# A change to a kernel

A Trainium2 kernel in raw Bass. Each change is traced through the code before it is run; then its result is given, and at the end why.

## The inputs

The reference program's inputs, by name, type and shape:

~~~text
L0_attn_x: float32 [2, 1024, 512]
L0_attn_w_qkv: float32 [768, 512]
L0_attn_b_qkv: float32 [768]
L0_attn_w_o: float32 [512, 512]
L0_attn_b_o: float32 [512]
L0_ffn_W: float32 [512, 512]
L0_ffn_lora_A: float32 [32, 512]
L0_ffn_lora_B: float32 [512, 32]
L0_ffn_magnitude: float32 [512]
L1_attn_w_qkv: float32 [768, 512]
L1_attn_b_qkv: float32 [768]
L1_attn_w_o: float32 [512, 256]
L1_attn_b_o: float32 [512]
L1_ffn_W_base: float32 [512, 512]
L1_ffn_b_base: float32 [512]
L1_ffn_W_router: float32 [8, 512]
L1_ffn_lora_A: float32 [8, 16, 512]
L1_ffn_lora_B: float32 [8, 512, 16]
~~~

## The kernel

This version passes the check below. Parts that the changes do not touch are left out, as marked.

~~~python
import itertools
from contextlib import ExitStack
import numpy as np
import concourse.bass as bass
from concourse import mybir
F32 = mybir.dt.float32
F32R = mybir.dt.float32r
BF16 = mybir.dt.bfloat16
U32 = mybir.dt.uint32
ALU = mybir.AluOpType
ACT = mybir.ActivationFunctionType
AX = mybir.AxisListType
P = 128
BATCH, SEQ, D = 2, 1024, 512
NT = SEQ // P
KC = D // P
HALF = 512
EPS = 1e-5
EXPERTS, RANK = 8, 16
ER = EXPERTS * RANK
NEG = -1e30
MOE_COLS = ER + EXPERTS + D
MOE_HALF = MOE_COLS // 2
BASE_FIRST = MOE_HALF - ER - EXPERTS
SHIFT_DELAY = 3
class Attention:
    def __init__(self, name, q_heads, kv_heads, dim, scale, row_tiles, rope, ahead, slack):
        self.name, self.dim, self.scale, self.rope = name, dim, scale, rope
# ... lines 29 to 37 left out
        self.qk_feats = self.q_feats + self.kv_feats
        self.feats = self.qk_feats + self.kv_feats
        self.heads = [(r, i) for r in range(row_tiles) for i in range(2)]
        self.qk_blocks = self.qk_feats // P
        self.part_rows = 3 * dim
# ... lines 43 to 97 left out
        self.slots = 3
        self.plan_products()
# ... lines 100 to 110 stand in the diff
        return self.products.index(product)
    def feature_order(self):
# ... lines 113 to 127 left out
        heads = [self.q_head(u, r, i) for u in range(self.units) for r, i in self.heads]
# ... lines 129 to 175 left out
A1 = Attention("std", 8, 8, 32, 1.0, 1, False, ahead=1.07, slack=12)
FFN_A, QKV0, WO0, FFN_B, MOE_A, QKV1, WO1, MOE_B = range(8)
LN_RANK = {FFN_A: 0, QKV0: 1, FFN_B: 2, MOE_A: 3, QKV1: 4, MOE_B: 5}
UPD_RANK = {FFN_A: 0, WO0: 1, FFN_B: 2, MOE_A: 3, WO1: 4, MOE_B: 5}
BIAS_RANK = {WO0: 0, MOE_A: 1, WO1: 2, MOE_B: 3}
MOE_RANK = {MOE_A: 0, MOE_B: 1}
CHAINS = [[FFN_A, QKV0], [WO0, FFN_B, MOE_A, QKV1], [WO1, MOE_B]]
ATT = {QKV0: A0, QKV1: A1}
# ... lines 184 to 190 stand in the diff
def plan_chain(chain):
    plain = [(st, t) for st in chain if st not in ATT for t in range(NT)]
# ... lines 193 to 199 stand in the diff
    elif chain[-1] in MOE_RANK:
        ticks.append(Tick())
    return ticks
TICKS = [plan_chain(c) for c in CHAINS]
TURNS = [it for ticks in TICKS for k in ticks for it in k.turns]
TURN_NO = {it: n for n, it in enumerate(TURNS)}
LN_NO = {it: n for n, it in enumerate([it for it in TURNS if it[0] in LN_RANK])}
LN_ITEMS = list(LN_NO)
def product_no(st, t):
    return UPD_RANK[st] * NT + t
class Signal:
    def __init__(self, nc, ctx, name, per_seq):
        self.sem = ctx.enter_context(nc.semaphore(name))
# ... lines 213 to 219 stand in the diff
            return ctx.enter_context(nc.sbuf_tensor(name, shape, dt))
        def signal(name, per_seq):
            return Signal(nc, ctx, name, per_seq)
# ... lines 223 to 226 left out
        features = sb("features", [P, KC * SEQ])
        xT = sb("xT", [P, 2, 2, KC, P], F32R)
        ops = sb("ops", [P, 20, SEQ], F32R)
        v_mem = sb("v_mem", [P, NT * 8 * 33])
        probs = sb("probs", [P, 6, 2, HALF])
        w_odd = sb("w_odd", [P, 2, KC * 768], F32R)
# ... lines 233 to 239 stand in the diff
        bx[MOE_B] = bx[MOE_A]
        identf = sb("identf", [P, P])
        causal = sb("causal", [P, HALF], BF16)
        unused = sb("unused", [P, 3, HALF], BF16)
        expert_no = sb("expert_no", [P, EXPERTS])
        minus_half = sb("minus_half", [P, 1])
# ... lines 246 to 252 stand in the diff
        route = sb("route", [P, 8])
        gate = sb("gate", [P, 2, EXPERTS])
# ... lines 255 to 262 left out
        work = probs.rearrange("p n c q -> p (n c q)")
        at = [0]
# ... lines 265 to 271 stand in the diff
        eff_mem = features[:, 0:KC * D]
        eff = eff_mem.rearrange("p (k n) -> p k n", k=KC)
        ones = features[:, 2600:2728]
# ... lines 275 to 282 stand in the diff
                   "O": [w_odd[:, 0, :], w_odd[:, 1, :]]}
        def weights(st, part):
            n = ATT[st].feats if st in ATT else MOE_COLS if st in MOE_RANK else D
            kc = 2 if st == WO1 else KC
# ... lines 287 to 289 left out
        def rope_set(n):
            prods = features[:, 2048 * n:2048 * (n + 1)].rearrange("p (n s) -> p n s", n=4)
# ... lines 292 to 297 stand in the diff
        def keys(a, u, i):
            first = 16384 + 1024 * (u // 2) if a is A0 else 12288 + 1024 * (2 * u + i)
            return ops_flat[:, first:first + 1024]
        def all_keys(a):
            return ops_flat[:, 16384:20480] if a is A0 else ops_flat[:, 12288:20480]
        def values(a):
            w = a.dim + 1
            return v_mem[:, 0:NT * 8 * w].rearrange("p (t h w) -> p t h w", t=NT, h=8)
        bank = ctx.enter_context(nc.psum_tensor("bank", [P, 8, 512], F32))
# ... lines 307 to 312 stand in the diff
        heads = bank[:, 6, :]
# ... lines 314 to 318 left out
        s_qkv_bias = ctx.enter_context(nc.semaphore("qkv_biases_loaded"))
# ... lines 320 to 326 left out
        keys_second_done = signal("second_keys_loaded", 32)
# ... lines 328 to 334 stand in the diff
        def chunks_before(st):
            return sum(chunks_of[:st])
        x_loaded = [signal(f"x_loaded{t}", 16) for t in range(NT)]
        x_stored = [signal(f"x_stored{t}", 16) for t in range(NT)]
# ... lines 339 to 344 stand in the diff
        xT_hi_ready = signal("xT_hi_ready", 8 * NT)
# ... lines 346 to 361 left out
        for st, a in ATT.items():
# ... lines 363 to 388 left out
        def turned_into(st, t, part):
# ... lines 390 to 400 stand in the diff
            m = rope_lanes[n]
            eng.wait_ge(s["read"].sem, s["read"].at(b, A0.product_no("qk", *ropes[n]) + 1))
            ops_of.tensor_tensor(prods[0:m, 0, :], prods[0:m, 0, :], prods[0:m, 3, :], ALU.subtract)
            ops_of.tensor_tensor(prods[0:m, 1, :], prods[0:m, 1, :], prods[0:m, 2, :], ALU.add).then_inc(s["turned"].sem, 1)
        def queries_count(u):
            return 32 if u == 0 else 64 * (u // 3) + (32 if u % 3 == 0 else 64)
        def normed(st, b, eng):
            eng.wait_ge(qs[st]["normed"].sem, qs[st]["normed"].at(b, ATT[st].chunks))
        block = ctx.enter_context(nc.Block())
        ropes = [(0, 0), (2, 0), (0, 1), (2, 1), (4, 0), (4, 1)]
        rope_lanes = [64, P, 64, P, P, P]
        @block.sync
        def _(sp):
# ... lines 414 to 428 left out
            def load_ones(st):
                a = ATT[st]
                sp.wait_ge(staged["ones"], 16)
                for r in range(a.row_tiles):
                    row, n = a.tile_rows * r + a.part_rows, all_keys(a).shape[1]
                    sp.dma_start(all_keys(a)[row:row + 2, :].bitcast(F32), scratch["ones"][:, 0:n]).then_inc(qs[st]["ones"].sem, 16)
            def load_biases():
# ... lines 436 to 442 stand in the diff
            def load_weights(b, st):
                name = {QKV0: "wqkv0", QKV1: "wqkv1", WO0: "wo0", WO1: "wo1", MOE_A: "base", MOE_B: "base"}.get(st, "dora")
                if name in staged:
                    sp.wait_ge(staged[name], 16)
# ... lines 447 to 468 left out
                sp.wait_ge(s["hi"].sem, s["hi"].at(b, n + 1))
# ... lines 470 to 473 left out
                sp.wait_ge(s["lo"].sem, s["lo"].at(b, n + 1))
# ... lines 475 to 498 left out
            def rotated_attention(b):
# ... lines 500 to 504 left out
                for u in range(a.units):
# ... lines 506 to 508 left out
                    if u + 3 < a.units:
                        sp.wait_ge(s["scored"].sem, s["scored"].at(b, (u + 1) * a.unit_events))
                        load_queries(b, u + 3, 0)
# ... lines 512 to 534 stand in the diff
                    load_shifts(b, QKV1, u, 1)
            def stage(name):
                sp.dma_start(scratch[name], W[name]).then_inc(staged[name], 16)
# ... lines 538 to 540 left out
            sp.wait_ge(s_eff["ready"], KC)
            sp.dma_start(scratch["dora"].rearrange("(k p) n -> p k n", p=P), eff).then_inc(s_scratch, 16)
            sp.wait_ge(s_scratch, 16)
            for b in range(BATCH):
# ... lines 545 to 556 left out
                rotated_attention(b)
# ... lines 558 to 564 stand in the diff
                standard_attention(b)
# ... lines 566 to 574 left out
        def _(pe):
# ... lines 576 to 585 left out
            def turn_x(b, st, t):
                n = TURN_NO[st, t]
                if st in WO_ATT:
                    if t == 0:
                        normed(QKV0 if st == WO0 else QKV1, b, pe)
                    src = features[:, t * D:(t + 1) * D]
                    kc = KC if st == WO0 else 2
# ... lines 593 to 599 stand in the diff
                last.then_inc(turned.sem, 1)
            def begin(b, st, t):
                n = product_no(st, t)
                pe.wait_ge(xT_ready.sem, xT_ready.at(b, TURN_NO[st, t] + 1))
# ... lines 604 to 619 left out
                pe.wait_ge(xT_ready.sem, xT_ready.at(b, TURN_NO[st, 4 * g + 3 if kind == "qk" else j] + 1))
# ... lines 621 to 625 left out
                    pe.wait_ge(s["read"].sem, s["read"].at(b, m - 2))
# ... lines 627 to 652 left out
                last.then_inc(s["product"].sem, 1)
# ... lines 654 to 658 left out
            def expert_half(b, st, t, first, between=None):
                n = begin(b, st, t) if first else product_no(st, t)
                if t == 0 and first:
                    pe.wait_ge(w_ready.sem, w_ready.at(b, chunks_before(st + 1)))
                cols = slice(0, MOE_HALF) if first else slice(MOE_HALF, MOE_COLS)
                last = three_passes(prod[n % 2][:, 1 if first else 0, 0:MOE_HALF], n, weights(st, 0)[:, :, cols],
                                    weights(st, 1)[:, :, cols], lora=not first, between=between)
                if first:
                    last.then_inc(hl_ready.sem, 1)
            def turn_hw(b, st, t):
                r = MOE_RANK[st] * NT + t
                pe.wait_ge(hw_ready.sem, hw_ready.at(b, r + 1))
                nc.tensor.transpose(hw_turns[r % 2], hw[r % 2], identf[:]).then_inc(hw_turned.sem, 1)
            def lora(b, st, t):
                n, r = product_no(st, t), MOE_RANK[st] * NT + t
                pe.wait_ge(hwT_ready.sem, hwT_ready.at(b, r + 1))
                mm(prod[n % 2][:, 1, MOE_HALF:MOE_HALF + BASE_FIRST], hwT[r % 2], wlora[:, 0:BASE_FIRST], start=True, stop=True)
                mm(prod[n % 2][:, 0, 0:MOE_HALF], hwT[r % 2], wlora[:, BASE_FIRST:], start=False, stop=True
                   ).then_inc(prod_ready.sem, 1)
            def ring_item(b, st, i):
                a, s = ATT[st], qs[st]
                kind, u, n = a.ring[i]
                dst = ring[i % 3]
                if i >= 3:
                    ring_free(b, st, i)
                elif i == 0:
                    pe.wait_ge(x_new.sem, x_new.at(b, product_no(FFN_A if st == QKV0 else MOE_A, NT)))
                if kind == "max":
                    t, kp, w, heads_in, diag = a.max_banks[n]
                    operands_ready(b, st, u, t)
                    for h, (r, hi) in enumerate(heads_in):
                        rows = a.score_rows(r, a.part_rows)
                        last = mm(dst[:, h * w:(h + 1) * w], queries(a, u)[rows, t // 4, hi, t % 4 * P:(t % 4 + 1) * P],
                                  keys(a, u, hi)[rows, HALF * kp:HALF * kp + w], start=True, stop=True)
                elif kind == "shift":
                    m = 8 * a.unit_heads
                    pe.wait_ge(s["shift"].sem, s["shift"].at(b, 2 * u + n + 1))
                    last = nc.tensor.transpose(dst[0:m, 0:P], shifts[:, n, 0:m].bitcast(F32), identf[:])
                else:
                    c = 2 * u + n
                    pe.wait_ge(s["raw"].sem, s["raw"].at(b, c + 1))
                    for j in range(4):
                        last = nc.tensor.transpose(dst[:, j * P:(j + 1) * P],
                                                   heads_raw[:, c % 2, j * P:(j + 1) * P], identf[:])
                last.then_inc(s["ring_full"].sem, 1)
            def operands_ready(b, st, u, t):
                a, s = ATT[st], qs[st]
                if a is A0:
# ... lines 707 to 709 left out
                    else:
                        if u == 0:
# ... lines 712 to 721 stand in the diff
                read, m = {"max": (s["max_done"], u * a.unit_max_ops + a.max_ops_to[n]), "shift": (s["shiftT"], 2 * u + n + 1),
                           "norm": (s["normed"], 2 * u + n + 1)}[kind]
                pe.wait_ge(read.sem, read.at(b, m))
# ... lines 725 to 730 stand in the diff
                    before = ticks[i - 1].product if i else None
                    if before is not None and before[0] not in MOE_RANK:
                        before = None
                    chunk = [0]
                    def lora_between():
# ... lines 736 to 762 stand in the diff
                ns = len(a.steps)
# ... lines 764 to 810 left out
                pe.wait_ge(s["read"].sem, s["read"].at(b, len(a.products)))
# ... lines 812 to 829 left out
        def _(dve):
            V = nc.vector
            def statistics(b, st, t):
# ... lines 833 to 838 left out
                else:
                    dve.wait_ge(x_new.sem, x_new.at(b, (LN_RANK[st] - 1) * NT + t + 1))
# ... lines 841 to 857 stand in the diff
                dve.wait_ge(xT_hi_ready.sem, xT_hi_ready.at(b, n + 1))
                V.tensor_tensor(turned_into(st, t, 1), turn[n % 2][:, 0:kc * P].rearrange("p (k c) -> p k c", k=kc),
                                turned_into(st, t, 0).bitcast(F32), ALU.subtract).then_inc(xT_ready.sem, 1)
            def epilogue(b, st, t):
                n = product_no(st, t)
                dve.wait_ge(prod_ready.sem, prod_ready.at(b, n + 1))
                if st in BIAS_RANK:
                    dve.wait_ge(x_biased.sem, x_biased.at(b, BIAS_RANK[st] * NT + t + 1))
                    if st in MOE_RANK:
                        first, rest = x[:, t, 0:BASE_FIRST], x[:, t, BASE_FIRST:]
                        dve.wait_ge(base_added.sem, base_added.at(b, MOE_RANK[st] * NT + t + 1))
                        V.scalar_tensor_tensor(first, prod[n % 2][:, 1, MOE_HALF:MOE_HALF + BASE_FIRST], 0.5, first,
                                               ALU.mult, ALU.add)
                        V.scalar_tensor_tensor(rest, prod[n % 2][:, 0, 0:MOE_HALF], 0.5, rest, ALU.mult, ALU.add
                                               ).then_inc(x_new.sem, 1)
                    else:
                        V.tensor_tensor(x[:, t, :], prod[n % 2][:, 0, :], x[:, t, :], ALU.add).then_inc(x_new.sem, 1)
                else:
                    V.tensor_tensor(x[:, t, :], prod[n % 2][:, 0, :], x[:, t, :], ALU.add
                                    ).then_inc(x_new.sem, 1)
            def routing(b, st, t):
# ... lines 879 to 881 left out
                V.max(top[:], logits).then_inc(route_top.sem, 1)
                dve.wait_ge(route_top.sem, route_top.at(b, r + 1))
                V.max_index(top_at[:], top[:], logits).then_inc(route_at.sem, 1)
                dve.wait_ge(x_biased.sem, x_biased.at(b, BIAS_RANK[st] * NT + t + 1))
                V.scalar_tensor_tensor(x[:, t, 0:BASE_FIRST], prod[n % 2][:, 1, ER + EXPERTS:MOE_HALF], 0.5,
                                       x[:, t, 0:BASE_FIRST], ALU.mult, ALU.add).then_inc(base_added.sem, 1)
# ... lines 888 to 900 stand in the diff
                wait(dve, hw_turned, b, r - 1)
                V.scalar_tensor_tensor(hw[r % 2].rearrange("p (e r) -> p e r", e=EXPERTS),
# ... lines 903 to 905 left out
            def heads_read(b, st, kind, j, g=0):
                a, s = ATT[st], qs[st]
                m = a.product_no(kind, j, g) if kind == "qk" else a.product_no(kind, j)
# ... lines 909 to 915 stand in the diff
                dve.wait_ge(s["product"].sem, s["product"].at(b, m + 1))
                if kind == "v":
                    n = a.kv_feats
                    into, bias = values(a)[:, j, :, 0:a.dim], bias_v[st][:, :]
                    if a.rope:
                        V.tensor_tensor(v_rest[:, j % 2, :], src[:, n:2 * n], bias, ALU.add).then_inc(s["rest"].sem, 1)
# ... lines 922 to 924 left out
                                    bias.rearrange("p (h d) -> p h d", h=8), ALU.add).then_inc(s["read"].sem, 1)
                elif a.rope:
# ... lines 927 to 930 left out
                        dve.wait_ge(s["lo"].sem, s["lo"].at(b, n - 1))
# ... lines 932 to 935 left out
                    for first, lanes in pieces:
                        for i, table in enumerate((cos, sin)):
                            last = V.scalar_tensor_tensor(prods[0:lanes.stop - lanes.start, first + i, :], src[lanes, :],
                                                          bias_qk0[lanes, j:j + 1], table[lanes, :], ALU.add, ALU.mult)
                    last.then_inc(s["read"].sem, 1)
# ... lines 941 to 986 stand in the diff
                src = ring[i % 3]
                dve.wait_ge(s["ring_full"].sem, s["ring_full"].at(b, i + 1))
                if kind == "max":
                    t, kp, w, heads_in, diag = a.max_banks[n]
                    masked = u * len(a.masked_ops) + sum(len(m[3]) for m in a.max_banks[:n] if m[4])
                    for h, head in enumerate(heads_in):
                        dst = maxes[:, u % 2, kp, a.heads.index(head), t:t + 1]
# ... lines 994 to 1006 left out
                elif kind == "shift":
# ... lines 1008 to 1011 left out
                    V.tensor_copy(shiftT[0:m, n, :], src[0:m, 0:P]).then_inc(s["shiftT"].sem, 1)
                else:
                    c = 2 * u + n
                    nh, d = a.unit_heads, a.dim
                    blocks = src.rearrange("p (g r) -> p g r", r=a.head_rows)
# ... lines 1017 to 1022 stand in the diff
                    dst = features[:, :].rearrange("p (t f) -> p t f", f=D)[
                        :, 4 * n:4 * n + 4, u * nh * d:(u + 1) * nh * d].rearrange("p t (h d) -> p t h d", h=nh)
                    V.tensor_tensor(dst, src.rearrange("p (t h r) -> p t h r", t=4, h=nh)[:, :, :, 0:d],
                                    inv_sum[:, 0:4 * nh].rearrange("p (t h) -> p t h", t=4).unsqueeze(3)
                                    .to_broadcast([P, 4, nh, d]), ALU.mult).then_inc(s["normed"].sem, 1)
# ... lines 1028 to 1049 left out
                V.tensor_tensor(eff[:, k, :], bank[:, k, :], eff[:, k, :], ALU.add).then_inc(s_eff["sum"], 1)
# ... lines 1051 to 1081 left out
        def _(act):
# ... lines 1083 to 1109 left out
            def rope_high(b, n):
                s = qs[QKV0]
                prods, hi, _ = rope_set(n % 2)
                act.wait_ge(s["turned"].sem, s["turned"].at(b, n + 1))
                if n >= 2:
                    act.wait_ge(rope_stored[n - 2].sem, rope_stored[n - 2].at(b, 96))
                m = rope_lanes[n]
# ... lines 1117 to 1142 stand in the diff
                        for p in before.heads:
                            if p[1:] in ropes and ropes.index(p[1:]) < 4:
# ... lines 1145 to 1181 left out
        def _(pool):
# ... lines 1183 to 1196 left out
            def split_chunk(b, st, k):
                n = chunks_before(st) + k + 1
                hi, lo = weights(st, 0)[:, k, :], weights(st, 1)[:, k, :]
                pool.wait_ge(w_hi_ready.sem, w_hi_ready.at(b, n))
                G.tensor_tensor(lo, lo.bitcast(F32), hi.bitcast(F32), ALU.subtract).then_inc(w_ready.sem, 1)
            def rstd_of(b, st, t):
# ... lines 1203 to 1211 stand in the diff
            def bias_x(b, st, t):
                if st not in BIAS_RANK:
                    return
                if st in LN_RANK:
                    pool.wait_ge(xn_ready.sem, xn_ready.at(b, LN_NO[st, t] + 1))
# ... lines 1217 to 1219 left out
            def v_ones(b, st):
                a, s = ATT[st], qs[st]
                pool.wait_ge(turned.sem, turned.at(b, TURN_NO[st, 0] + 1))
                G.memset(values(a)[:, :, :, a.dim:a.dim + 1], 1.0).then_inc(s["v_ones"].sem, 1)
            def rope_low(b, n):
                s = qs[QKV0]
                prods, hi, lo = rope_set(n % 2)
                pool.wait_ge(s["hi"].sem, s["hi"].at(b, n + 1))
                m = rope_lanes[n]
# ... lines 1229 to 1239 stand in the diff
                        if nb < BATCH and nst not in WO_ATT and 2 <= t < 2 + chunks_of[nst]:
                            split_chunk(nb, nst, t - 2)
                        if st in ATT and t == 0:
                            v_ones(b, st)
                        bias_x(b, st, t)
                    if att == QKV0 and i:
                        for p in ticks[i - 1].heads:
                            if p[1:] in ropes:
                                n = ropes.index(p[1:])
                                if n < 4:
                                    rope_low(b, n)
                                else:
                                    rope_sums(pool, G, b, n)
            def attention(b, st):
                a, s = ATT[st], qs[st]
                ns = len(a.steps)
                for g in range(a.units * ns):
# ... lines 1257 to 1286 left out
def kernel(**inputs):
# ... lines 1288 to 1294 left out
    b_qkv0, b_qkv1 = a["L0_attn_b_qkv"][A0.feature_order()], a["L1_attn_b_qkv"][A1.feature_order()]
    arrays = {
# ... lines 1297 to 1300 left out
        "wqkv0": a["L0_attn_w_qkv"].T[:, A0.feature_order()],
# ... lines 1302 to 1309 stand in the diff
    }
    arrays = {f"{n}_dram": np.ascontiguousarray(v) for n, v in arrays.items()}
    nc = bacc.Bacc("TRN2", target_bir_lowering=False, num_devices=1)
    w = {n[:-5]: nc.dram_tensor(n, v.shape, F32, kind="ExternalInput").ap() for n, v in arrays.items()}
# ... lines 1314 to 1321 stand in the diff
~~~

## The check

Each version is built for the chip and then run in the instruction-level simulator with its race detector on. The run must end, and the outputs must be finite and agree with the reference within bounds. A version can fail by a data race, a semaphore race, a deadlock, NaN or inf, wrong values, a read of memory that it has not written, or a refusal by the build. The simulator fills memory that was never written with NaN and refuses most reads of bytes that still belong to an earlier tile. The race detector takes semaphore waits and drains, with what follows from them, as order. Queue order serves between TensorE's matmuls and transposes, except in the row-tile case below; on another engine it does not order a compute instruction's write after an earlier compute instruction's read, whatever the distance. It also counts as data races, when nothing orders them, two engines on one PSUM bank and 32-partition quadrant, reads included; two matmuls from different row tiles of one tiling mode into one bank and quadrant; and two Pool instructions in which different Q7 cores both read or both write the same 16 partitions, the cores being counted from each operand's start partition. A wait on an engine's compute instruction covers its earlier compute instructions. Most reads of SBUF or PSUM bytes last written under another tensor's name are refused, padding included.

## Change 1, to the kernel above

~~~diff
--- before.py
+++ after.py
@@ -100,11 +100,12 @@
     def plan_products(self):
         first, second = [("v", t) for t in range(4)], [("v", t) for t in range(4, NT)]
         if self.rope:
-            order = [(0, 0), (1, 0), (2, 0), first, (0, 1), (1, 1), (2, 1), (3, 0), (4, 0), (3, 1), (4, 1), second]
-            self.begun = {8: 3, 9: 6, 10: 9, 11: 12}
+            order = [(0, 0), (1, 0), (2, 0), first, (0, 1), (1, 1), (2, 1), second, (3, 0), (4, 0), (3, 1), (4, 1)]
+            self.ring_in = {8: (1, 1, 2, 2), 9: (1, 1, 2, 2), 10: (2, 2, 2, 2), 11: (2, 2, 2, 2)}
         else:
             order = [(0, 0), (1, 0), first, (3, 0), (0, 1), (1, 1), (3, 1), second, (2, 1), (2, 0)]
-            self.begun = {5: 2, 6: 4, 7: 6, 8: 9, 9: 12}
+            self.ring_in = {5: (0, 0, 1, 1), 6: (1, 1, 1, 1), 8: (0, 0, 1, 1), 9: (1, 1, 2, 2)}
+        self.begun = {k: sum(sum(n) for m, n in self.ring_in.items() if m <= k) for k in self.ring_in}
         self.ticks = [item if isinstance(item, list) else [("qk", *item)] for item in order]
         self.products = [p for tick in self.ticks for p in tick]
     def product_no(self, *product):
@@ -184,7 +185,8 @@
 WO_ATT = {WO0: A0, WO1: A1}
 ATT_OF_CHAIN = {0: QKV0, 1: QKV1}
 HOME = {FFN_A: "E", QKV0: "O", WO0: "O", FFN_B: "E", MOE_A: "X", QKV1: "O", WO1: "E", MOE_B: "O"}
-STAT_SLOTS = 6
+STAT_SLOTS = 8
+XN_SLOTS = 6
 class Tick:
     def __init__(self, turns=(), product=None, heads=()):
         self.turns, self.product, self.heads = list(turns), product, list(heads)
@@ -193,7 +195,7 @@
     ticks = [Tick([it], plain[n - 1] if n else None) for n, it in enumerate(plain)] + [Tick([], plain[-1])]
     if chain[-1] in ATT:
         st, a = chain[-1], ATT[chain[-1]]
-        early = len(plain) - (3 if chain[-2] in MOE_RANK else 4)
+        early = len(plain) - 3
         ticks += [Tick([], None, p) for p in a.ticks]
         for t in range(NT):
             ticks[early + t].turns.append((st, t))
@@ -213,7 +215,7 @@
         self.per_seq = per_seq
     def at(self, b, n):
         return b * self.per_seq + n
-def build(nc, x_in, W, scratch, k_rows, q_rows, out):
+def build(nc, x_in, W, scratch, k_rows, q_rows, k1_rows, q1_rows, out):
     ctx = ExitStack()
     with ctx:
         def sb(name, shape, dt=F32):
@@ -233,7 +235,6 @@
         wlora = sb("wlora", [P, D])
         bias_qk0 = sb("bias_qk0", [P, 5])
         bias_qk1 = sb("bias_qk1", [P, 4])
-        bias_head1 = sb("bias_head1", [32, 16])
         bias_v = {QKV0: sb("bias_v0", [P, 128]), QKV1: sb("bias_v1", [P, 256])}
         v_rest = sb("v_rest", [P, 2, 128])
         bx = {WO0: sb("bo0", [P, D]), WO1: sb("bo1", [P, D]), MOE_A: sb("bbase", [P, D])}
@@ -246,7 +247,9 @@
         stats = sb("stats", [P, 2, 6])
         mv = sb("mv", [P, STAT_SLOTS, 2])
         var_eps = sb("var_eps", [P, STAT_SLOTS, 1])
+        minus_mean = sb("minus_mean", [P, STAT_SLOTS, 1])
         rstd = sb("rstd", [P, STAT_SLOTS, 1])
+        ln_bias = sb("ln_bias", [P, STAT_SLOTS, 1])
         top = sb("top", [P, 8])
         top_at = sb("top_at", [P, 8], U32)
         top_atf = sb("top_atf", [P, 2])
@@ -265,7 +268,7 @@
         def carve(n):
             at[0] += n
             return work[:, at[0] - n:at[0]]
-        xn = [carve(D) for _ in range(2)]
+        xn = [carve(D) for _ in range(XN_SLOTS)]
         cos_t = carve(SEQ)
         sin_t = heads_raw.rearrange("p n s -> p (n s)")
         assert at[0] <= 6144
@@ -275,8 +278,8 @@
         dora_a = features[0:32, 2728:3240]
         dora_b = features[0:32, 3240:3752]
         magnitude = heads_raw[:, 0, :]
-        dora_sq = work[:, 1024:3072].rearrange("p (k n) -> p k n", k=KC)
-        dora_norm, dora_inv, dora_scale = (work[:, 3072 + D * i:3072 + D * (i + 1)] for i in range(3))
+        dora_sq = v_mem[:, 0:KC * D].rearrange("p (k n) -> p k n", k=KC)
+        dora_norm, dora_inv, dora_scale = (work[:, 4096 + D * i:4096 + D * (i + 1)] for i in range(3))
         ops_flat = ops.rearrange("p n s -> p (n s)")
         regions = {"E": [ops_flat[:, 0:2048], ops_flat[:, 2048:4096]],
                    "X": [ops_flat[:, 4096:7168], ops_flat[:, 7168:10240]],
@@ -292,6 +295,8 @@
             hi, lo = (ops_flat[:, 2048 * n + 1024 * i:2048 * n + 1024 * (i + 1)].rearrange("p (m s) -> p m s", m=2)
                       for i in range(2))
             return prods, hi, lo
+        def high_low(n):
+            return (features[:, 1024 * (n % 4) + HALF * i:1024 * (n % 4) + HALF * (i + 1)].bitcast(F32R) for i in range(2))
         def queries(a, u):
             first = 10240 + 2048 * (u % 3) if a is A0 else 4096 + 2048 * u
             return ops_flat[:, first:first + 2048].rearrange("p (c i s) -> p c i s", c=2, i=2)
@@ -307,6 +312,7 @@
         turn = [bank[:, 0, :], bank[:, 1, :]]
         prod = [bank[:, 2:4, :], bank[:, 4:6, :]]
         qkv_banks = [bank[:, 6, :], bank[:, 3, :], bank[:, 2, :]]
+        numbers = bank[:, 7, 2 * P:2 * P + EXPERTS]
         hw_turns = [bank[:, 7, 0:P], bank[:, 7, P:2 * P]]
         scores = bank[:, 0:4, :]
         ring = [bank[:, 4, :], bank[:, 5, :], bank[:, 7, :]]
@@ -328,7 +334,10 @@
         queries_first = signal("first_queries_loaded", 32)
         queries_in = [signal(f"queries_loaded{n}", (160, 192, 128)[n]) for n in range(3)]
         rope_stored = [signal(f"rope_stored{n}", 96) for n in range(6)]
-        copied = {(j, g): signal(f"high_copied{j}_{g}", 16) for j in range(4) for g in range(2)}
+        blocks1 = [p[1:] for p in A1.products if p[0] == "qk"]
+        block_stored = [signal(f"std_block_stored{n}", 48) for n in range(8)]
+        std_keys = {(h, g): signal(f"std_keys_loaded{h}_{g}", 16) for h in range(2) for g in range(2)}
+        std_queries = {(u, g): signal(f"std_queries_loaded{u}_{g}", 16) for u in range(4) for g in range(2)}
         chunks_of = [2 if st == WO1 else KC for st in range(8)]
         w_hi_ready = signal("w_hi_ready", sum(chunks_of))
         w_ready = signal("w_ready", sum(chunks_of))
@@ -339,6 +348,9 @@
         ln_stat = signal("ln_stat", 6 * NT)
         ln_mv = signal("ln_mv", 6 * NT)
         ln_eps = signal("ln_eps", 6 * NT)
+        ln_minus = signal("ln_minus", 6 * NT)
+        ln_scaled = signal("ln_scaled", 6 * NT)
+        numbers_ready = signal("numbers_ready", 2)
         ln_rstd = signal("ln_rstd", 6 * NT)
         xn_ready = signal("xn_ready", 6 * NT)
         turned = signal("turned", 8 * NT)
@@ -390,11 +402,6 @@
             if st in ATT:
                 return xT_group[st][t // 4][:, part, :, t % 4 * P:(t % 4 + 1) * P]
             return xT[:, product_no(st, t) % 2, part, 0:chunks_of[st], :]
-        def head_rows1(j, h, g):
-            u, i = divmod(4 * (j // 2) + h, 2)
-            if j % 2 == 0:
-                return (queries(A1, u)[32 * n:32 * (n + 1), g, i, :] for n in range(2))
-            return (keys(A1, u, i)[32 * n:32 * (n + 1), HALF * g:HALF * (g + 1)] for n in (0, 2))
         def rope_sums(eng, ops_of, b, n):
             s = qs[QKV0]
             prods, _, _ = rope_set(n % 2)
@@ -436,7 +443,7 @@
                 for dst, src in ((bx[WO0], W["bo0"]), (bx[WO1], W["bo1"]), (bx[MOE_A], W["bbase"])):
                     sp.dma_start(dst[:, :], src.partition_broadcast(P)).then_inc(s_w, 16)
                 sp.dma_start(wlora[:, :], W["lora_b"]).then_inc(s_w, 16)
-                for dst, src in ((bias_qk0, W["bias_qk0"]), (bias_qk1, W["bias_qk1"]), (bias_head1, W["bias_head1"]),
+                for dst, src in ((bias_qk0, W["bias_qk0"]), (bias_qk1, W["bias_qk1"]),
                                  (bias_v[QKV0], W["bias_v0"].partition_broadcast(P)),
                                  (bias_v[QKV1], W["bias_v1"].partition_broadcast(P))):
                     sp.dma_start(dst[:, :], src).then_inc(s_qkv_bias, 16)
@@ -512,23 +519,34 @@
                         load_queries(b, u + 3, 1)
                     if u in (3, 4):
                         load_weights(b, FFN_B if u == 3 else MOE_A)
-            def copy_high(b):
+            def standard_operands(b):
                 a, s = A1, qs[QKV1]
-                m = 0
-                for kind, j, *g in a.products:
-                    if kind == "v":
-                        continue
-                    m += 1
-                    sp.wait_ge(s["hi"].sem, s["hi"].at(b, m))
-                    cols = slice(HALF * g[0], HALF * (g[0] + 1))
-                    if j % 2 == 0:
-                        mem = ops_flat[:, 4096 + 2048 * j:4096 + 2048 * (j + 2)].bitcast(F32).rearrange(
-                            "p (u c m) -> p u c m", u=2, c=2)[:, :, g[0], :]
-                    else:
-                        mem = ops_flat[:, 12288 + 2048 * (j - 1):12288 + 2048 * (j + 1)].bitcast(F32).rearrange(
-                            "p (h s) -> p h s", h=4)[:, :, cols]
-                    to = 64 if j % 2 == 0 else 32
-                    sp.dma_start(mem[to:to + 32], mem[0:32]).then_inc(copied[j, g[0]].sem, 16)
+                for n, (j, g) in enumerate(blocks1):
+                    rows = (k1_rows if j % 2 else q1_rows)[4 * (j // 2):4 * (j // 2) + 4].rearrange(
+                        "h (p d) s -> p h d s", p=3)[:, :, :, HALF * g:HALF * (g + 1)]
+                    hi, lo = (m.bitcast(F32) for m in high_low(n))
+                    sp.wait_ge(s["hi"].sem, s["hi"].at(b, n + 1))
+                    sp.dma_start(rows[0], hi).then_inc(block_stored[n].sem, 16)
+                    sp.dma_start(rows[1 if j % 2 else 2], hi).then_inc(block_stored[n].sem, 16)
+                    sp.wait_ge(s["read"].sem, s["read"].at(b, a.product_no("qk", j, g) + 1))
+                    sp.dma_start(rows[2 if j % 2 else 1], lo).then_inc(block_stored[n].sem, 16)
+                    if n % 2 == 1:
+                        load_standard(b, n - 1)
+                        load_standard(b, n)
+            def load_standard(b, n):
+                j, g = blocks1[n]
+                half = slice(HALF * g, HALF * (g + 1))
+                sp.wait_ge(block_stored[n].sem, block_stored[n].at(b, 48))
+                if j % 2:
+                    first = 12288 + 4096 * (j // 2)
+                    dst = ops_flat[0:A1.part_rows, first:first + 4096].bitcast(F32).rearrange("p (h s) -> p h s", h=4)
+                    sp.dma_start(dst[:, :, half], k1_rows[4 * (j // 2):4 * (j // 2) + 4, :, half].rearrange("h p s -> p h s")
+                                 ).then_inc(std_keys[j // 2, g].sem, 16)
+                else:
+                    for u in (j, j + 1):
+                        sp.dma_start(queries(A1, u)[0:A1.part_rows, g, :, :].bitcast(F32),
+                                     q1_rows[2 * u:2 * u + 2, :, half].rearrange("h p s -> p h s")
+                                     ).then_inc(std_queries[u, g].sem, 16)
             def standard_attention(b):
                 for u in range(A1.units):
                     load_shifts(b, QKV1, u, 0)
@@ -558,7 +576,7 @@
                 after(b, WO0)
                 load_weights(b, QKV1)
                 load_ones(QKV1)
-                copy_high(b)
+                standard_operands(b)
                 after(b, QKV1)
                 load_weights(b, WO1)
                 load_weights(b, MOE_B)
@@ -593,7 +611,7 @@
                 else:
                     l = LN_NO[st, t]
                     pe.wait_ge(xn_ready.sem, xn_ready.at(b, l + 1))
-                    src, kc = xn[l % 2], KC
+                    src, kc = xn[l % XN_SLOTS], KC
                 wait(pe, xT_ready, b, n - 1)
                 for k in range(kc):
                     last = nc.tensor.transpose(turn[n % 2][:, k * P:(k + 1) * P], src[:, k * P:(k + 1) * P], identf[:])
@@ -712,10 +730,9 @@
                             pe.wait_ge(keys_second_done.sem, keys_second_done.at(b, 32))
                         pe.wait_ge(queries_in[u % 3].sem, queries_in[u % 3].at(b, queries_count(u)))
                 else:
-                    for j in (u // 2 * 2, u // 2 * 2 + 1):
-                        for g in range(1 + (t >= 4 or u > 0)):
-                            pe.wait_ge(s["read"].sem, s["read"].at(b, a.product_no("qk", j, g) + 1))
-                            pe.wait_ge(copied[j, g].sem, copied[j, g].at(b, 16))
+                    for g in range(1 + (t >= 4 or u > 0)):
+                        pe.wait_ge(std_keys[u // 2, g].sem, std_keys[u // 2, g].at(b, 16))
+                        pe.wait_ge(std_queries[u, g].sem, std_queries[u, g].at(b, 16))
             def ring_free(b, st, i):
                 a, s = ATT[st], qs[st]
                 kind, u, n = a.ring[i - 3]
@@ -725,6 +742,7 @@
             def chain(b, c):
                 ticks, att = TICKS[c], ATT_OF_CHAIN.get(c)
                 first_heads = len(ticks) - (len(ATT[att].ticks) if att else 0)
+                ring_no = [0]
                 for i, tick in enumerate(ticks):
                     for it in tick.turns:
                         turn_x(b, *it)
@@ -736,27 +754,25 @@
                         chunk[0] += 1
                         if chunk[0] == 2 and before is not None:
                             lora(b, *before)
-                    def turn_between():
+                    def heads_between():
                         chunk[0] += 1
                         if chunk[0] == 2 and before is not None:
-                            turn_hw(b, *before)
+                            lora(b, *before)
+                        for _ in range(in_chunk[chunk[0] - 1]):
+                            ring_item(b, att, ring_no[0])
+                            ring_no[0] += 1
+                    if before is not None:
+                        turn_hw(b, *before)
                     if tick.product is not None and tick.product[0] in MOE_RANK:
-                        expert_half(b, *tick.product, True)
-                        if before is not None:
-                            turn_hw(b, *before)
-                        expert_half(b, *tick.product, False, between=lora_between)
+                        expert_half(b, *tick.product, True, between=lora_between)
+                        expert_half(b, *tick.product, False)
                     elif tick.product is not None:
                         product(b, *tick.product)
                     elif tick.heads:
+                        in_chunk = ATT[att].ring_in.get(i - first_heads, (0, 0, 0, 0))
                         for p in tick.heads:
-                            heads_product(b, att, *p, between=turn_between)
-                        if before is not None:
-                            lora(b, *before)
-                        h = i - first_heads
-                        for n in range(ATT[att].begun.get(h - 1, 0), ATT[att].begun.get(h, 0)):
-                            ring_item(b, att, n)
+                            heads_product(b, att, *p, between=heads_between)
                     elif before is not None:
-                        turn_hw(b, *before)
                         lora(b, *before)
             def attention(b, st):
                 a, s = ATT[st], qs[st]
@@ -841,17 +857,11 @@
                 V.bn_stats(stats[:, i, :], x[:, t, :]).then_inc(ln_stat.sem, 1)
                 dve.wait_ge(ln_stat.sem, ln_stat.at(b, n + 1))
                 V.bn_aggr(mv[:, n % STAT_SLOTS, :], stats[:, i, :]).then_inc(ln_mv.sem, 1)
-            def normalise(b, st, t):
-                if st not in LN_RANK:
-                    return
-                n = LN_NO[st, t]
-                dve.wait_ge(ln_rstd.sem, ln_rstd.at(b, n + 1))
-                if n >= 2:
-                    dve.wait_ge(turned.sem, turned.at(b, TURN_NO[LN_ITEMS[n - 2]] + 1))
-                elif b > 0:
-                    dve.wait_ge(turned.sem, turned.at(b - 1, TURN_NO[LN_ITEMS[n - 2]] + 1))
-                V.tensor_scalar(xn[n % 2], x[:, t, :], mv[:, n % STAT_SLOTS, 0:1], rstd[:, n % STAT_SLOTS, :],
-                                ALU.subtract, ALU.mult).then_inc(xn_ready.sem, 1)
+                dve.wait_ge(ln_mv.sem, ln_mv.at(b, n + 1))
+                V.tensor_scalar(var_eps[:, n % STAT_SLOTS, :], mv[:, n % STAT_SLOTS, 1:2], EPS, None, ALU.add
+                                ).then_inc(ln_eps.sem, 1)
+                V.tensor_scalar(minus_mean[:, n % STAT_SLOTS, :], mv[:, n % STAT_SLOTS, 0:1], -1.0, None, ALU.mult
+                                ).then_inc(ln_minus.sem, 1)
             def turned_lo(b, st, t):
                 n = TURN_NO[st, t]
                 kc = chunks_of[st]
@@ -888,13 +898,14 @@
             def weigh(b, st, t):
                 n, r = product_no(st, t), MOE_RANK[st] * NT + t
                 dve.wait_ge(route_exp.sem, route_exp.at(b, 2 * (r + 1)))
+                dve.wait_ge(numbers_ready.sem, numbers_ready.at(b, MOE_RANK[st] + 1))
                 V.tensor_scalar(route[:, 1:2], route[:, 0:1], 1.0, 0.5, ALU.add, ALU.mult).then_inc(route_sum.sem, 1)
-                V.tensor_scalar(gate[:, 1, :], expert_no[:], top_atf[:, 1:2], route[:, 0:1], ALU.is_equal, ALU.mult
+                V.tensor_scalar(gate[:, 1, :], numbers, top_atf[:, 1:2], route[:, 0:1], ALU.is_equal, ALU.mult
                                 ).then_inc(route_second.sem, 1)
                 dve.wait_ge(route_sum.sem, route_sum.at(b, r + 1))
                 V.reciprocal(route[:, 2:3], route[:, 1:2]).then_inc(route_inv.sem, 1)
                 dve.wait_ge(route_second.sem, route_second.at(b, r + 1))
-                V.scalar_tensor_tensor(gate[:, 0, :], expert_no[:], top_atf[:, 0:1], gate[:, 1, :], ALU.is_equal, ALU.add
+                V.scalar_tensor_tensor(gate[:, 0, :], numbers, top_atf[:, 0:1], gate[:, 1, :], ALU.is_equal, ALU.add
                                        ).then_inc(gate_sum.sem, 1)
                 dve.wait_ge(route_inv.sem, route_inv.at(b, r + 1))
                 dve.wait_ge(gate_sum.sem, gate_sum.at(b, r + 1))
@@ -909,7 +920,7 @@
                 src = qkv_banks[m % 3]
                 if m == 0:
                     if b == 0:
-                        dve.wait_ge(s_qkv_bias, 16 * 5)
+                        dve.wait_ge(s_qkv_bias, 16 * 4)
                     if a.rope:
                         dve.wait_ge(tables_loaded.sem, tables_loaded.at(b, 32))
                         dve.wait_ge(s_scratch, 16)
@@ -941,46 +952,39 @@
                     if (j, g) in ropes and n < 4:
                         rope_sums(dve, V, b, n)
                 else:
-                    dve.wait_ge(s["hi"].sem, s["hi"].at(b, sum(p[0] == "qk" for p in a.products[:m + 1])))
-                    for h in range(4):
-                        hi, lo = head_rows1(j, h, g)
-                        last = V.scalar_tensor_tensor(lo, src[32 * h:32 * (h + 1), :], bias_head1[:, 4 * j + h:4 * j + h + 1],
-                                                      hi.bitcast(F32), ALU.add, ALU.subtract)
-                    last.then_inc(s["read"].sem, 1)
+                    n = blocks1.index((j, g))
+                    hi, lo = high_low(n)
+                    dve.wait_ge(s["hi"].sem, s["hi"].at(b, n + 1))
+                    V.scalar_tensor_tensor(lo, src, bias_qk1[:, j:j + 1], hi.bitcast(F32), ALU.add, ALU.subtract
+                                           ).then_inc(s["read"].sem, 1)
             def begin_chain(b, c):
                 ticks = TICKS[c]
-                for i in range(2):
-                    for it in ticks[i].turns:
+                for tick in ticks[0:3]:
+                    for it in tick.turns:
                         statistics(b, *it)
-                for it in ticks[0].turns:
-                    normalise(b, *it)
             def chain(b, c):
                 ticks, att = TICKS[c], ATT_OF_CHAIN.get(c)
                 first_heads = len(ticks) - (len(ATT[att].ticks) if att else 0)
-                for i in range(len(ticks) + 1):
-                    tick = ticks[i] if i < len(ticks) else Tick()
+                ring_no = 0
+                for i, tick in enumerate(ticks):
                     experts = tick.product is not None and tick.product[0] in MOE_RANK
-                    before = [ticks[i - n].product if 0 <= i - n < len(ticks) else None for n in (1, 2)]
-                    if before[1] is not None and before[1][0] in MOE_RANK:
-                        epilogue(b, *before[1])
-                    if before[0] is not None and before[0][0] not in MOE_RANK:
-                        epilogue(b, *before[0])
+                    before = ticks[i - 1].product if i else None
                     for it in tick.turns:
                         turned_lo(b, *it)
-                    for it in ticks[i + 2].turns if i + 2 < len(ticks) else ():
+                    if before is not None:
+                        epilogue(b, *before)
+                    for it in ticks[i + 3].turns if i + 3 < len(ticks) else ():
                         statistics(b, *it)
                     if experts:
                         routing(b, *tick.product)
-                    for it in ticks[i + 1].turns if i + 1 < len(ticks) else ():
-                        normalise(b, *it)
-                    if experts:
                         weigh(b, *tick.product)
                     if tick.heads:
+                        h = i - first_heads
+                        for _ in range(sum(ATT[att].ring_in.get(h, ()))):
+                            ring_read(b, att, ring_no)
+                            ring_no += 1
                         for p in tick.heads:
                             heads_read(b, att, *p)
-                        h = i - first_heads
-                        for n in range(ATT[att].begun.get(h - 1, 0), ATT[att].begun.get(h, 0)):
-                            ring_read(b, att, n)
             def ring_read(b, st, i):
                 a, s = ATT[st], qs[st]
                 kind, u, n = a.ring[i]
@@ -1017,6 +1021,9 @@
                     wait(dve, s["normed"], b, c)
                     if c == 0 and a.rope:
                         dve.wait_ge(s["lo"].sem, s["lo"].at(b, 6))
+                    elif c == 0:
+                        for stored in block_stored[4:]:
+                            dve.wait_ge(stored.sem, stored.at(b, 48))
                     V.reciprocal(inv_sum[:, 0:4 * nh].unsqueeze(2), blocks[:, :, d:d + 1]).then_inc(s["inv"].sem, 1)
                     dve.wait_ge(s["inv"].sem, s["inv"].at(b, c + 1))
                     width = a.q_feats
@@ -1117,26 +1124,47 @@
                 A.copy(hi[0:m], prods[0:m, 0:2, :]).then_inc(s["hi"].sem, 1)
             def heads_high(b, j, g):
                 a, s = A1, qs[QKV1]
-                m = a.product_no("qk", j, g)
+                m, n = a.product_no("qk", j, g), blocks1.index((j, g))
                 if m == 0 and b == 0:
-                    act.wait_ge(s_qkv_bias, 16 * 5)
+                    act.wait_ge(s_qkv_bias, 16 * 4)
                 act.wait_ge(s["product"].sem, s["product"].at(b, m + 1))
-                for h in range(4):
-                    hi, _ = head_rows1(j, h, g)
-                    last = A.activation(hi, qkv_banks[m % 3][32 * h:32 * (h + 1), :], ACT.Identity,
-                                        bias=bias_qk1[32 * h:32 * (h + 1), j:j + 1])
-                last.then_inc(s["hi"].sem, 1)
+                if n >= 4:
+                    act.wait_ge(block_stored[n - 4].sem, block_stored[n - 4].at(b, 48))
+                hi, _ = high_low(n)
+                A.activation(hi, qkv_banks[m % 3], ACT.Identity, bias=bias_qk1[:, j:j + 1]).then_inc(s["hi"].sem, 1)
+            def normalise(b, st, t):
+                if st not in LN_RANK:
+                    return
+                n = LN_NO[st, t]
+                i = n % STAT_SLOTS
+                act.wait_ge(ln_rstd.sem, ln_rstd.at(b, n + 1))
+                act.wait_ge(ln_minus.sem, ln_minus.at(b, n + 1))
+                A.mul(ln_bias[:, i, :], minus_mean[:, i, :], rstd[:, i, :]).then_inc(ln_scaled.sem, 1)
+                act.wait_ge(ln_scaled.sem, ln_scaled.at(b, n + 1))
+                if n >= XN_SLOTS:
+                    act.wait_ge(turned.sem, turned.at(b, TURN_NO[LN_ITEMS[n - XN_SLOTS]] + 1))
+                elif b > 0:
+                    act.wait_ge(turned.sem, turned.at(b - 1, TURN_NO[LN_ITEMS[n - XN_SLOTS]] + 1))
+                A.activation(xn[n % XN_SLOTS], x[:, t, :], ACT.Identity, bias=ln_bias[:, i, :], scale=rstd[:, i, :]
+                             ).then_inc(xn_ready.sem, 1)
             def chain(b, c):
                 ticks, att = TICKS[c], ATT_OF_CHAIN.get(c)
+                for tick in ticks[0:2]:
+                    for it in tick.turns:
+                        normalise(b, *it)
                 for i, tick in enumerate(ticks):
                     for st, t in tick.turns:
                         copy_turned(b, st, t)
+                        if t == 0 and st in WO_ATT:
+                            A.copy(numbers, expert_no[:]).then_inc(numbers_ready.sem, 1)
                         nb, nst = (b, st + 1) if st < MOE_B else (b + 1, FFN_A)
                         if nb < BATCH and nst not in WO_ATT and 2 <= t < 2 + chunks_of[nst]:
                             split_chunk(nb, nst, t - 2)
                     before = ticks[i - 1] if i else Tick()
                     if before.product is not None and before.product[0] in MOE_RANK:
                         copy_hw(b, *before.product)
+                    for it in ticks[i + 2].turns if i + 2 < len(ticks) else ():
+                        normalise(b, *it)
                     if tick.product is not None and tick.product[0] in MOE_RANK:
                         gate_exp(b, *tick.product)
                     if att == QKV0:
@@ -1203,9 +1231,6 @@
                 if st not in LN_RANK:
                     return
                 n = LN_NO[st, t]
-                pool.wait_ge(ln_mv.sem, ln_mv.at(b, n + 1))
-                G.tensor_scalar(var_eps[:, n % STAT_SLOTS, :], mv[:, n % STAT_SLOTS, 1:2], EPS, None, ALU.add
-                                ).then_inc(ln_eps.sem, 1)
                 pool.wait_ge(ln_eps.sem, ln_eps.at(b, n + 1))
                 G.tensor_tensor(rstd[:, n % STAT_SLOTS, :], var_eps[:, n % STAT_SLOTS, :], minus_half[:, :], ALU.pow
                                 ).then_inc(ln_rstd.sem, 1)
@@ -1229,11 +1254,11 @@
                 G.tensor_tensor(lo[0:m], prods[0:m, 0:2, :], hi[0:m].bitcast(F32), ALU.subtract).then_inc(s["lo"].sem, 1)
             def chain(b, c):
                 ticks, att = TICKS[c], ATT_OF_CHAIN.get(c)
-                for tick in ticks[0:2]:
+                for tick in ticks[0:3]:
                     for it in tick.turns:
                         rstd_of(b, *it)
                 for i, tick in enumerate(ticks):
-                    for it in ticks[i + 2].turns if i + 2 < len(ticks) else ():
+                    for it in ticks[i + 3].turns if i + 3 < len(ticks) else ():
                         rstd_of(b, *it)
                     for st, t in tick.turns:
                         nb, nst = (b, st + 1) if st < MOE_B else (b + 1, FFN_A)
@@ -1302,8 +1327,7 @@
         "bias_qk0": b_qkv0[:A0.qk_feats].reshape(-1, P).T, "bias_v0": b_qkv0[A0.qk_feats:],
         "wo0": a["L0_attn_w_o"].T[A0.output_order()], "bo0": a["L0_attn_b_o"],
         "wqkv1": a["L1_attn_w_qkv"].T[:, A1.feature_order()],
-        "bias_qk1": b_qkv1[:A1.qk_feats].reshape(-1, P).T, "bias_head1": b_qkv1[:A1.qk_feats].reshape(-1, 32).T,
-        "bias_v1": b_qkv1[A1.qk_feats:],
+        "bias_qk1": b_qkv1[:A1.qk_feats].reshape(-1, P).T, "bias_v1": b_qkv1[A1.qk_feats:],
         "wo1": a["L1_attn_w_o"].T, "bo1": a["L1_attn_b_o"],
         "base": np.concatenate([lora_a, a["L1_ffn_W_router"], a["L1_ffn_W_base"]], axis=0).T, "bbase": a["L1_ffn_b_base"],
         "lora_b": a["L1_ffn_lora_B"].transpose(0, 2, 1).reshape(ER, D),
@@ -1314,8 +1338,9 @@
     scratch = {n: nc.dram_tensor(f"staging_{n}", w[n].shape if n in w else (D, D), F32, kind="Internal").ap()
                for n in ("ones", "wqkv0", "wo0", "base", "wqkv1", "wo1", "dora")}
     out = nc.dram_tensor("out_dram", (BATCH, SEQ, D), F32, kind="ExternalOutput").ap()
-    rows = {n: nc.dram_tensor(f"{n}_dram", (heads, 48, SEQ), F32, kind="Internal").ap()
-            for n, heads in (("key_rows", 8), ("query_rows", 32))}
-    build(nc, w.pop("x"), w, scratch, rows["key_rows"], rows["query_rows"], out)
+    rows = [nc.dram_tensor(f"{n}_dram", shape, F32, kind="Internal").ap()
+            for n, shape in (("key_rows", (8, 48, SEQ)), ("query_rows", (32, 48, SEQ)),
+                             ("standard_key_rows", (8, 96, SEQ)), ("standard_query_rows", (8, 96, SEQ)))]
+    build(nc, w.pop("x"), w, scratch, *rows, out)
     r = run_bass_kernel_spmd(nc, [arrays], core_ids=[0])
     return r.results[0]["out_dram"]
~~~

### Trace

1. Diff in order.
- `plan_products`: A0 order puts `second` at tick 7. `ring_in` gives ring items per chunk, and `begun` is its running sum.
- `STAT_SLOTS` 8, `XN_SLOTS` 6, `early` always len-3.
- `bias_head1` dropped. `minus_mean` and `ln_bias` added.
- `xn` has six slots in `work` 0:3072, `cos_t` 3072:4096, `dora_sq` in `v_mem`, DoRA vectors at 4096:5632.
- `high_low` stages in `features`. `numbers` is bank 7, columns 256:264.
- Signals `block_stored`, `std_keys`, `std_queries`, `ln_minus`, `ln_scaled`, `numbers_ready`.
- SP: `copy_high` becomes a store to and load from DRAM rows.
- PE: `turn_hw` first, `lora` inside the first half, ring items inside head products.
- DVE: epilogues one tick late, statistics three ahead. ACT: `normalise` two ahead. Pool: `rstd_of` three ahead.
- Host: two DRAM row tensors.

2. Is `x` final when statistics read it? Chain 0: FFN_A t is a product at tick t+1 and `epilogue` runs at t+2. QKV0 t is in tick 5+t, with statistics at t+2, after the epilogue. Chain 1: plain has 24 items, MOE_A t is a product at 17+t with epilogue at 18+t. QKV1 t is in tick 21+t, with statistics at 18+t. Both are tight but in order. The last MOE_B epilogue falls in the appended `Tick()`, so dropping `len(ticks) + 1` loses nothing.

3. Statistic slots. Ticks 21 to 23 hold two items each. Statistics at DVE tick i cover tick i+3, after `turned_lo` of tick i. At most six items lie in between, fewer than eight. `turned_lo` follows `xT_hi_ready`, `turned`, `xn_ready` and `ln_rstd`, so Pool's read of `var_eps` and ACT's reads of `minus_mean` and `rstd` from eight items back are finished. `mv` readers are DVE ops, and the next `dve.wait_ge(ln_mv.sem, ...)` covers them. `ln_bias` is rewritten after `ln_scaled` of a later item, which covers the older activation.

4. `xn` slots. The second item of tick 23 is normalised at ACT tick 21 and waits for n-6, an item of tick 20, which PE has already turned. An item of tick 24 waits on tick 21 at ACT tick 22. No cycle. The `b-1` branch uses the negative index into `LN_ITEMS` correctly.

5. Does ACT's read of x[t] race with an update? `bias_x` waits on `xn_ready` for LN stages. A DVE epilogue waits on `prod_ready`, which follows the transpose of that xn. Closed.

6. Bank 7 is the sharp spot: DVE reads `numbers` while PE writes `hw_turns` and ACT reads them. Before weigh(r), DVE runs epilogue(r-1), waiting on `prod_ready`. That comes from `lora(r-1)`, which follows `turn_hw(r-1)` and waits on `hwT_ready`, ACT's read of the bank. `turn_hw(r)` waits on `hw_ready`, which follows both reads of `numbers`. For r = 0, DVE waits on `numbers_ready`.

7. ACT's write of `numbers` follows `copy_turned` of WO t=0, thus `turned`, and PE waited there for `normed` of every chunk, so ring bank 7 is idle. Ring item 2 of QKV1 overwrites `numbers` only after the last `weigh`, and WO1 t=0 rewrites them. The fp32 ScalarE write to PSUM is legal, and each Vector op has one PSUM tensor input.

8. Expert order. Lora(n-1) inside the first half of n touches prod[(n-1)%2], the half touches prod[n%2]: other banks. `hl_ready` needs lora(n-1), which needs `hwT_ready` from ACT tick i, before `gate_exp`. ACT's intervening `normalise` needs statistics from DVE tick i-1. No cycle.

9. Standard operands. A1 blocks are (0,0),(1,0),(3,0),(0,1),(1,1),(3,1),(2,1),(2,0). For n=0, rows[0] and rows[2] get hi and rows[1] gets lo: hi, lo, hi at partitions 0, 32, 64, matching the old queries. For n=1: hi, hi, lo, matching the old keys. Destinations 12288 + 4096(j//2) and `queries(A1, u)` match `keys` and `queries`. Each `block_stored` totals 48, each load signal 16.

10. Staging reuse. ACT waits for block_stored[n-4] at 48 before hi. DVE writes lo after `hi`, so it inherits that wait. The `norm` write into `features` waits on block_stored[4:]. Loads over the MOE_A weights (4096:10240) follow a QKV1 product's completion on PE, later than the weights' last matmul. Where `xT_group` lies is left out; query loads for u=2,3 follow the last block's read, later than the old direct writes.

11. Ring progress for A1. Ticks 5 and 6 issue items 0 to 5. By width these are t 0 to 3 (1+1+2+2 banks), needing blocks 0 and 1, loaded at n=1. Tick 8 needs blocks 3 and 4; n=5 loads the latter after the read of tick 6. PE reaches tick 8 without blocking these. DVE reads the ring before the product, and `ring_free` of i-3 is satisfiable.

12. Ring progress for A0. 28 items run over ticks 8 to 11, and u=0 with t>=4 is reached by tick 10. Ropes 0 to 3 end at tick 6. SP's order of second-half loads is left out; if they followed ropes 4 and 5 this would hang, but no printed line says so.

13. Could `in_chunk[chunk[0] - 1]` overrun for a v tick with four products? That depends on whether v products call `between`, which is left out.

14. Setup. `bias_qk0`, `bias_qk1` and two v biases make four DMAs, matching `16 * 4`. `dora_sq` is 2048 of 2112 `v_mem` columns; 5632 is below 6144. `cos_t` meets neither xn nor the DoRA vectors.

15. Weighing: every printed chain closes. The riskiest new access is the DVE read of `numbers` in bank 7, closed by the epilogue's wait on `prod_ready` and by `hw_ready`. What remains is in unseen lines: v products' `between` and A0's load order. The forecast is a pass.

Verdict before the run: it passes the check (chance of passing: 70 in 100).

### Result

The version deadlocked.

~~~text
DeadlockException: Deadlock detected!
simulate(): machine quiescent with 21 timeline(s) still parked — deadlock:
  core 0 I-10942: parked on SemWait { wait: SyncWait { sync_type: semaphore, id: 217, ant_name: Some("rot_ring_full"), wait_mode: sem_ge_imm, wait_value: Some(66), wait_reg: None }, receive_overhead_ns: 11 }
  core 0 I-1475: parked on SemWait { wait: SyncWait { sync_type: semaphore, id: 223, ant_name: Some("rot_exp_done"), wait_mode: sem_ge_imm, wait_value: Some(9), wait_reg: None }, receive_overhead_ns: 29 }
  core 0 I-15743: parked on SemWait { wait: SyncWait { sync_type: semaphore, id: 210, ant_name: Some("rot_roped"), wait_mode: sem_ge_imm, wait_value: Some(6), wait_reg: None }, receive_overhead_ns: 4 }
  core 0 I-167: parked on SemWait { wait: SyncWait { sync_type: semaphore, id: 211, ant_name: Some("rot_high_parts"), wait_mode: sem_ge_imm, wait_value: Some(6), wait_reg: None }, receive_overhead_ns: 0 }
  core 0 I-18192: parked on SemWait { wait: SyncWait { sync_type: semaphore, id: 211, ant_name: Some("rot_high_parts"), wait_mode: sem_ge_imm, wait_value: Some(6), wait_reg: None }, receive_overhead_ns: 35 }
[cut]
~~~

## Trying a fix

In the printed part of a cut message, one wait wants `rot_roped` at 6, as `rope_high(b, 5)` does through `s["turned"]`, and two want `rot_high_parts` at 6, which follows it. `ropes[5]` is `(4, 1)`. Pool alone makes ropes 4 and 5, in `chain`, from `ticks[i - 1].heads`. The change puts `second` at head tick 7, so `(4, 1)` moves from tick 10 to 11, the last. Pool's `i` ends there, so it never looks back at tick 11, and `rope_sums(pool, G, b, 5)` is never issued. The waits on `rot_exp_done` and `rot_ring_full` are likely held up behind ACT. Pool needs one empty tick more. Swapping blocks would part `(3, 1)` from its partner. ACT's look-back is sound: it takes ropes below 4, ending at tick 6.

~~~diff
--- before.py
+++ after.py
@@ -1258,5 +1258,5 @@
                     for it in tick.turns:
                         rstd_of(b, *it)
-                for i, tick in enumerate(ticks):
+                for i, tick in enumerate(ticks + [Tick()]):
                     for it in ticks[i + 3].turns if i + 3 < len(ticks) else ():
                         rstd_of(b, *it)
~~~

The empty tick has no turns, the look-ahead is guarded, and `ticks[i - 1]` is the last real tick, so Pool issues the sixth sum once DVE has read `(4, 1)`. That read needs no later Pool work, so no cycle arises; chains without rotated heads issue nothing more. The remaining risk is a fault in the standard operands, the second batch or left-out lines, which the first run never reached. Chance of passing: 77 in 100.

The patched version passed the check.

The run confirms that the missing sixth sum was what stopped the first run, and that nothing behind it fails the check; the patched version was not run on a chip. It cures the fault and gives up no part of the change: the empty tick adds the skipped sums, and no wait besides theirs. That a swap "would part `(3, 1)` from its partner" is a guess at left-out lines, given without a likely.

## Why change 1 failed

A wait can pass only if every increment that it counts is issued. Before the change the trailing `second` tick gave Pool its last look back, and so protected rope 5. DVE could not stand in, as it makes sums only under `n < 4`. A chip would hang too (not run); the Trainium skill's "Debugging Trainium Hangs" lists unsatisfiable semaphore waits as a usual cause.

The trace in hindsight. Step 12 fell short: it followed ropes 0 to 3 to tick 6 and weighed ropes 4 and 5 only as a question of SP's load order, assuming that their sums are still issued. Step 1 had recorded `second` at tick 7 without asking which consumers run one tick behind their product.

The printed Pool loop, with its `ticks[i - 1].heads`, could have been run through its last trip. Step 2 even checked this very shape for the DVE epilogue and the appended `Tick()`, but `plan_chain` appends that tick only for a chain that ends in a `MOE_RANK` stage, which chain 0 does not. Pool's loop was not checked for it.

Step 15's claim that every printed chain closes is false. The patched version passes with the lines behind the doubts of steps 12 and 13 unchanged, so those doubts did not cause this result.

To carry over. When a reorder changes which item is last in a software-pipelined schedule, run the last trip of every engine's loop that handles items of an earlier tick, and count the increments issued against the highest value waited for.
